# A change to a kernel

A Trainium2 kernel in raw Bass. Each change is traced through the code before it is run; then its result is given, and at the end why.

## The inputs

From the reference program:

~~~python
kernel_name = 'mk_xattn_ffn_d1_seqx_r4_3b9cda'
~~~

The reference program's inputs, by name, type and shape:

~~~text
x: float32 [8, 256, 512]
ctx_2048: float32 [8, 256, 512]
mask_Bx1x2048_fk1: float32 [8, 1, 512]
L0_xattn_Wq: float32 [256, 256]
L0_xattn_bq: float32 [256]
L0_xattn_Wk: float32 [256, 256]
L0_xattn_bk: float32 [256]
L0_xattn_Wv: float32 [256, 256]
L0_xattn_bv: float32 [256]
L0_ffn_router_w: float32 [8, 512]
L0_ffn_shared_gate: float32 [352, 512]
L0_ffn_shared_up: float32 [352, 512]
L0_ffn_shared_down: float32 [512, 352]
L0_ffn_w_gate: float32 [8, 352, 512]
L0_ffn_w_up: float32 [8, 352, 512]
L0_ffn_w_down: float32 [8, 512, 352]
~~~

## The kernel

This version passes the check below. Parts that the changes do not touch are left out, as marked.

~~~python
import concourse.bass as bass
from concourse import mybir
from contextlib import ExitStack
F32 = mybir.dt.float32
BF = mybir.dt.bfloat16
U32 = mybir.dt.uint32
I32 = mybir.dt.int32
ALU = mybir.AluOpType
ACT = mybir.ActivationFunctionType
AX = mybir.AxisListType
B = 8
T = 512
NU = 16
NG = 32
NE = 8
NTILE = 39
NP = 20
NPRE = 3
NX = 105
NK = 108
QP = (0, 0, 1, 1, 0, 2)
KP = (0, 1, 0, 1, 2, 0)
SP = (0, .4, 2.0, 2.8)
STP = (.8, 1.2, 1.6, 2.4)
AVP = 3.2
IW = (128, 128, 96)
class Queue:
    def __init__(self):
        self.items = []
    def at(self, when, emit):
        self.items.append((when, len(self.items), emit))
    def run(self, eng):
        for _, _, emit in sorted(self.items, key=lambda x: x[:2]):
            emit(eng)
class Chain:
    def __init__(self, sem):
        self.sem, self.n = sem, 0
    def step(self, eng, ins):
        ins.then_inc(self.sem, 1)
        self.n += 1
        eng.wait_ge(self.sem, self.n)
def xattn_moe(nc, x, ctx, mask, maskc, wqkv, bqk, bv, sg, su, sd, we, out):
    prt = nc.dram_tensor("scr_parts", (NU, 2, 128, 3, T), BF, kind="Internal").ap()
    auxq = nc.dram_tensor("scr_auxq", (B, 9, T), BF, kind="Internal").ap()
    auxk = nc.dram_tensor("scr_auxk", (B, 12, T), BF, kind="Internal").ap()
    sums = nc.dram_tensor("scr_sums", (NU, 8, T), F32, kind="Internal").ap()
    recs = nc.dram_tensor("scr_recs", (NU, 128, 32), F32, kind="Internal").ap()
    xs = nc.dram_tensor("scr_xs", (256 * NP, T), BF, kind="Internal").ap()
    ys = nc.dram_tensor("scr_ys", (128 * NTILE, T), BF, kind="Internal").ap()
    stack = ExitStack()
    with stack:
        def sb(name, shape, dt):
            return stack.enter_context(nc.sbuf_tensor(name, shape, dt))
        def sem(name):
            return stack.enter_context(nc.semaphore(name))
        X = sb("X", [128, 16, T], F32)
        ident = sb("ident", [128, 128], F32)
        identb = sb("identb", [128, 128], BF)
        SW = sb("SW", [128, 4384], F32)
        sgw = SW[:, 0:1440].rearrange("p (k i) -> p k i", k=4)
        suw = SW[:, 1440:2848].rearrange("p (k i) -> p k i", k=4)
        sdw = SW[:, 2848:4384].rearrange("p (k i) -> p k i", k=3)
        YB0 = sb("YB0", [128, 8, T], BF)
        BIG = sb("BIG", [128, 8, 4352], BF)
        big = BIG[:, :, :].rearrange("p e n -> p (e n)")
        QK = big[:, 0:24576].rearrange("p (a b c d) -> p a b c d", a=3, b=2, c=8)
        late = big[:, 24576:34816].bitcast(F32)
        VT = late[:, 0:4096].rearrange("p (a b c d) -> p a b c d", a=2, b=4, c=16)
        FB = late[:, 4096:5120].rearrange("p (a t) -> p a t", a=2)
        E = sb("E", [128, 4, 4, T], F32)
        CT = sb("CT", [128, 2, 2, T], F32)
        XN = sb("XN", [128, 2, 2, T], F32)
        WP = sb("WP", [128, 3072], F32)
        WQ = WP[:, 0:1536].rearrange("p (a b c) -> p a b c", a=3, b=2)
        PT = WP[:, 1536:3072].bitcast(BF).rearrange("p (a b c) -> p a b c", a=2, b=3)
        ML = sb("ML", [128, 2, 4, T], F32)
        MB, U, A = ML[:, 0, 0:2, :], ML[:, 0, 2:4, :], ML[:, 1, 0:2, :]
        RB, T1 = ML[:, 1, 2, :], ML[:, 1, 3, :]
        bvB = sb("bvB", [128, 256], F32)
        bqkc = sb("bqkc", [128, 4], F32)
        smc = sb("smc", [128, 32], F32)
        TM = sb("TM", [128, B, 32], F32)
        zero = sb("zero", [128, 1], F32)
        mhalf = sb("mhalf", [128, 4], F32)
        MX = sb("MX", [128, 2, 16], F32)
        NR = sb("NR", [128, 16], F32)
        NMP = sb("NMP", [128, 2, 4, 12], BF)
        NT = sb("NT", [12, T], BF)
        SM = sb("SM", [128, 32], F32)
        RC = sb("RC", [128, 32], F32)
        ST6 = sb("ST6", [128, 4, 6], F32)
        MV = sb("MV", [128, 4, 2], F32)
        VE = sb("VE", [128, 4], F32)
        R0 = sb("R0", [128, 4], F32)
        RT = sb("RT", [128, 4], F32)
        RR = sb("RR", [128, 2, 4], F32)
        NMR = sb("NMR", [128, 2, 4], F32)
        iotai = sb("iotai", [128, NTILE], I32)
        iotaf = sb("iotaf", [128, NTILE], F32)
        rev8 = sb("rev8", [128, 8], F32)
        M8 = sb("M8", [128, 16, 2], F32)
        SL = sb("SL", [128, 2, 16], U32)
        ET = sb("ET", [128, NTILE], I32)
        PS = stack.enter_context(nc.psum_tensor("PS", [128, 8, T], F32))
        AVB, MIS = 6, 7
        misb = PS[0:12, MIS, :].bitcast(BF)
        qkf = QK[:, :, :, :, :].rearrange("p a b c d -> p (a b c d)")
        ef = E[:, :, :, :].rearrange("p a b c -> p (a b c)")
        MK = ef[:, 1536:1568]
        Z = ef[:, 1568:1664].rearrange("p (k t) -> p k t", k=3)
        ZP = ef[:, 1664:1808].bitcast(BF).rearrange("p (r k t) -> p r k t", r=3, k=3)
        yT = [E[:, b, :, :] for b in range(4)]
        TH = WP[:, 2048:3072].rearrange("p (a n) -> p a n", a=2)
        Y = [CT[:, :, :, :].rearrange("p a b n -> p (a b) n"), XN[:, :, :, :].rearrange("p a b n -> p (a b) n")]
        YBF = [YB0[:, 0:4, :], YB0[:, 4:8, :]] + [ML[:, 0, 2 * i:2 * i + 2, :].rearrange("p a t -> p (a t)").bitcast(BF)
                                                  .rearrange("p (a t) -> p a t", a=4) for i in range(2)]
        HS = WP[:, 0:2048].rearrange("p (r a n) -> p r a n", r=2, a=2)
        HS2 = ML[:, 1, :, :]
        H2 = (3, 0, 1, 2)
        at = [2944]
        def table(shape, dt=F32, rows=128):
            n = 1
            for k in shape:
                n *= k
            v = late[0:rows, at[0]:at[0] + n]
            at[0] += n
            if dt is not F32:
                v = v.bitcast(dt)
            return v if len(shape) == 1 else v.rearrange("p (a b) -> p a b", a=shape[0])
        LG = table([T], rows=8)
        LT, LE = table([4, 8]), table([4, 8])
        LM, LS = table([4]), table([4])
        EQ = table([4, 8])
        OH = [table([16, 8]), table([16, 8])]
        MM, PF, TT, S0, S1, PO = (table([16, 8]) for _ in range(6))
        CM = late[:, at[0] - 512:at[0] - 512 + 8 * NTILE].rearrange("p (a b) -> p a b", b=8)
        NI = table([8], I32)
        TC, I0, I1, BX = (table([8]) for _ in range(4))
        SF = table([16])
        EF = table([NTILE])
        tri, ones = table([128]), table([128])
        rv = rev8[:, :].rearrange("p (o a) -> p o a", o=1).broadcast_to([128, 4, 8])
        cf = CT[:, :, :, :].rearrange("p a b n -> p (a b n)").bitcast(BF)
        xf = XN[:, :, :, :].rearrange("p a b n -> p (a b n)").bitcast(BF)
        XS = [cf[:, 1024 * i:1024 * i + 1024].rearrange("p (a n) -> p a n", a=2) for i in range(2)]
        XT = [cf[:, 2048 + 1024 * i:3072 + 1024 * i].rearrange("p (k n) -> p k n", k=4) for i in range(2)]
        YS = [xf[:, 1024 * i:1024 * i + 1024].rearrange("p (a n) -> p a n", a=2) for i in range(2)]
        HT = [xf[:, 2048 + 768 * i:2816 + 768 * i].rearrange("p (k n) -> p k n", k=3) for i in range(2)]
        HE = E[:, 2, 0, 0:384].bitcast(BF).rearrange("p (a n) -> p a n", a=2)
        GB = E[:, 0, 0:4, :].rearrange("p a t -> p (a t)").bitcast(BF).rearrange("p (a t) -> p a t", a=8)
        def qb(u):
            return (u % 3 - 1) % 3
        s = {n: sem(n) for n in (
            "we", "fill", "fz", "tr", "M", "rt", "sc", "yb", "xt", "xte", "g2", "th2", "h2", "d2", "de2", "ga", "hp", "ht", "hte",
            "w1", "w2", "tm", "fr0", "fr1", "pt0", "pt1",
            "w", "sw", "msk", "ax", "axw", "id", "vt1", "cst", "S", "mx", "nm", "nmt", "nmc", "ST", "ex", "av",
            "ave", "mm", "me", "qk", "vv", "vs", "fr", "pt", "sr", "rc", "rw", "rb", "a", "lnA", "lnP", "lnB", "xn",
            "dch", "pch", "ach", "gu", "te", "th", "h", "lg", "dn", "de", "ba", "y", "le", "rx", "out", "c1")}
        s_x = [sem(f"x{i}") for i in range(B)]
        s_ct = [sem(f"ct{i}") for i in range(2)]
        s_mb = [sem(f"mb{i}") for i in range(2)]
        s_pw = [sem(f"pw{i}") for i in range(2)]
        s_ld = [sem(f"ld{i}") for i in range(3)]
        s_nl = [sem(f"nl{i}") for i in range(2)]
        s_u = [sem(f"u{i}") for i in range(2)]
        s_ys = [sem(f"ys{i}") for i in range(2)]
        s_xs = [sem(f"xs{i}") for i in range(2)]
        s_g = [sem(f"gth{i}") for i in range(8)]
        pe, act, dve, pool, sp = (Queue() for _ in range(5))
        dch, pch = Chain(s["dch"]), Chain(s["pch"])
        uses = []
        for w in range(NU):
            uses += [(w - 3 + 8.6 / 32, ("q", w)), (w - 3 + 16.6 / 32, ("k", w)), (w - 2 + 28.6 / 32, ("v", w))]
        for g in range(NG):
            uses.append(((g // 2 - 1 + 24.5 / 32) if g % 2 == 0 else (g // 2 + 4.5 / 32), ("n", g)))
        uses.sort()
        mi = {name: i for i, (_, name) in enumerate(uses)}
        mt = {name: t for t, name in uses}
        def load_x(b):
            return lambda e: e.dma_start(X[:, 2 * b:2 * b + 2, :], x[b].rearrange("(o p) t -> p o t", p=128))\
                .then_inc(s_x[b], 16)
        def load_source(e, b):
            e.dma_start(CT[:, b % 2, :, :], ctx[b].rearrange("(o p) t -> p o t", p=128)).then_inc(s_ct[b % 2], 16)
        def load_mask(e, b):
            e.dma_start(MB[:, b % 2, :], mask[b:b + 1, :].broadcast_to([128, T])).then_inc(s_mb[b % 2], 16)
        def load_one(e):
            load_x(1)(e)
            load_source(e, 1)
            load_mask(e, 1)
        def sp_setup(e):
            e.dma_start(MK[:, :], mask.rearrange("b (c t) -> (b c) t", t=32)).then_inc(s["msk"], 16)
            load_x(0)(e)
            e.dma_start(WQ[:, 0, :, :], wqkv[:, 0]).then_inc(s["w"], 16)
            e.dma_start(bqkc[:, :], bqk).then_inc(s["w"], 16)
            load_source(e, 0)
            e.dma_start(WQ[:, 1, :, :], wqkv[:, 1]).then_inc(s["w1"], 16)
            load_mask(e, 0)
            load_one(e)
            e.wait_ge(s["ax"], 1)
            for r, (p, k) in enumerate([(0, 0), (1, 0), (2, 0)] + [(p, 1) for p in QP]):
                e.dma_start(auxq[:, r, :].rearrange("b (c t) -> b c t", t=32), ZP[:, p, k, :]).then_inc(s["axw"], 16)
            for r, p in enumerate(KP):
                e.dma_start(auxk[:, 3 + r, :].rearrange("b (c t) -> b c t", t=32), ZP[:, p, 2, :])\
                    .then_inc(s["axw"], 16)
            e.dma_start(auxk[:, 0:3, :].rearrange("b r t -> b (r t)"), ef[0:8, 0:768].bitcast(BF))\
                .then_inc(s["axw"], 16)
            e.dma_start(auxk[:, 9:12, :].rearrange("b r t -> b (r t)"), ef[0:8, 768:1536].bitcast(BF))\
                .then_inc(s["axw"], 16)
            e.dma_start(WQ[:, 2, :, :], wqkv[:, 2]).then_inc(s["w2"], 16)
            e.dma_start(bvB[:, :], bv.broadcast_to([128, 256])).then_inc(s["cst"], 16)
            e.dma_start(smc[:, :], maskc).then_inc(s["cst"], 16)
        def fill_slots(i):
            def f(e):
                if i == 0:
                    e.wait_ge(s["fz"], 1)
                e.dma_start(xs[256 * i:256 * i + 256].rearrange("(a p) t -> p a t", p=128), YB0[:, 0:2, :])\
                    .then_inc(s["fill"], 16)
            return f
        for i in range(NP):
            sp.at(3.27 + .5 * i, fill_slots(i))
        def load_tm(e):
            m8 = mask.rearrange("b (c t) -> b c t", t=32)
            for b in range(B):
                e.dma_start(TM[:, b, :], m8[b:b + 1].broadcast_to([8, 16, 32])).then_inc(s["tm"], 16)
        sp.at(0.01, load_tm)
        for b in range(2, B):
            sp.at(2 * b - 6 + .02, load_x(b))
        def load_shared(e):
            e.dma_start(SW[:, 0:1440], sg).then_inc(s["sw"], 16)
            e.dma_start(SW[:, 1440:2848], su).then_inc(s["sw"], 16)
            e.dma_start(SW[:, 2848:4384], sd).then_inc(s["sw"], 16)
        sp.at(10.02, load_shared)
        sp.at(-20, sp_setup)
        def load_expert(i):
            def emit(e):
                e.dma_start(BIG[:, i, :], we[i]).then_inc(s["we"], 16)
            return emit
        def pool_setup(e):
            e.memset(mhalf[:, :], -0.5)
            e.memset(zero[:, :], 0.0)
            e.memset(YB0[:, 0:2, :], 0.0).then_inc(s["fz"], 1)
            e.memset(ident[:, :], 0.0).then_inc(s["id"], 1)
            e.wait_ge(s["id"], 1)
            e.affine_select(out=ident[:, :], in_=ident[:, :], compare_op=ALU.not_equal, fill=1.0, base=0,
                            pattern=[[-1, 128]], channel_multiplier=1).then_inc(s["id"], 1)
            e.memset(identb[:, :], 0.0).then_inc(s["id"], 1)
            e.wait_ge(s["id"], 3)
            e.affine_select(out=identb[:, :], in_=identb[:, :], compare_op=ALU.not_equal, fill=1.0, base=0,
                            pattern=[[-1, 128]], channel_multiplier=1).then_inc(s["id"], 1)
            e.iota(iotai[:, :], [[1, NTILE]], base=0, channel_multiplier=0).then_inc(s["id"], 1)
            e.wait_ge(s["id"], 5)
            e.tensor_copy(iotaf[:, :], iotai[:, :]).then_inc(s["id"], 1)
            e.wait_ge(s["id"], 6)
            e.tensor_scalar(rev8[:, :], iotaf[:, 0:8], -1.0, 8.0, ALU.mult, ALU.add).then_inc(s["id"], 1)
        pool.at(-20, pool_setup)
        def dve_setup(e):
            e.memset(VT[:, :, :, :, :], 1.0).then_inc(s["vt1"], 1)
        dve.at(-10.5, dve_setup)
        def dve_aux(e):
            e.memset(ef[0:8, 0:768].bitcast(BF), -1000.0)
            e.memset(ef[0:8, 768:1536].bitcast(BF), 1.0)
            e.wait_ge(s["msk"], 16)
            e.tensor_scalar(Z[:, 0, :], MK[:, :], -1.0, -1000.0, ALU.add, ALU.mult)
            e.tensor_scalar(Z[:, 1, :], MK[:, :], 1.0, None, ALU.mult)
            dch.step(e, e.tensor_scalar(Z[:, 2, :], MK[:, :], -1.0, 1000000.0, ALU.add, ALU.mult))
            dch.step(e, e.tensor_copy(ZP[:, 0, :, :], Z[:, :, :]))
            dch.step(e, e.tensor_tensor(Z[:, :, :], Z[:, :, :], ZP[:, 0, :, :], ALU.subtract))
            dch.step(e, e.tensor_copy(ZP[:, 1, :, :], Z[:, :, :]))
            e.tensor_tensor(ZP[:, 2, :, :], Z[:, :, :], ZP[:, 1, :, :], ALU.subtract).then_inc(s["ax"], 1)
        dve.at(-15, dve_aux)
        def norm(n, tA, tP, tB, tN):
            k = 2 if n < 8 else 4
            x0 = 2 * n if n < 8 else 4 * (n - 8)
            def stage_a(e):
                if n < 8:
                    e.wait_ge(s_x[n], 16)
                else:
                    e.wait_ge(s["a"], 4 * (n - 7))
                if n:
                    e.wait_ge(s["lnB"], n)
                for i in range(k):
                    dch.step(e, e.bn_stats(ST6[:, i, :], X[:, x0 + i, :]))
                for i in range(k):
                    ins = e.bn_aggr(MV[:, i, :], ST6[:, i, :])
                dch.step(e, ins)
                e.tensor_scalar(VE[:, 0:k], MV[:, 0:k, 1], 1e-5, None, ALU.add).then_inc(s["lnA"], 1)
            def stage_p(e):
                e.wait_ge(s["lnA"], n + 1)
                if n:
                    e.wait_ge(s["lnB"], n)
                e.tensor_tensor(R0[:, 0:k], VE[:, 0:k], mhalf[:, 0:k], ALU.pow).then_inc(s["lnP"], 1)
            def stage_b(e):
                e.wait_ge(s["lnP"], n + 1)
                if n >= 2:
                    e.wait_ge(s["xn"], n - 1)
                r, t, rr = R0[:, 0:k], RT[:, 0:k], RR[:, n % 2, 0:k]
                dch.step(e, e.tensor_tensor(t, r, r, ALU.mult))
                dch.step(e, e.tensor_tensor(t, t, VE[:, 0:k], ALU.mult))
                dch.step(e, e.tensor_scalar(t, t, -0.5, 1.5, ALU.mult, ALU.add))
                dch.step(e, e.tensor_tensor(rr, r, t, ALU.mult))
                e.scalar_tensor_tensor(NMR[:, n % 2, 0:k], MV[:, 0:k, 0], -1.0, rr, ALU.mult, ALU.mult)\
                    .then_inc(s["lnB"], 1)
            def normalise(e):
                e.wait_ge(s["lnB"], n + 1)
                if n < 8:
                    if n >= 2:
                        e.wait_ge(s["mm"], mi["q", 2 * n - 3] + 1)
                    dst = XN[:, n % 2, :, :]
                else:
                    if n >= 10:
                        e.wait_ge(s["gu"], tuse[n - 10] + 1)
                        e.wait_ge(s["ba"], n - 9)
                        e.wait_ge(s["yb"], n - 9)
                    else:
                        e.wait_ge(s["mm"], mi["v" if n == 8 else "q", 15] + 1)
                    dst = Y[n % 2]
                for i in range(k):
                    ins = e.activation(dst[:, i, :], X[:, x0 + i, :], ACT.Identity,
                                       bias=NMR[:, n % 2, i:i + 1], scale=RR[:, n % 2, i:i + 1])
                ins.then_inc(s["xn"], 1)
            dve.at(tA, stage_a)
            pool.at(tP, stage_p)
            dve.at(tB, stage_b)
            act.at(tN, normalise)
        def project_qk(w, i):
            b, o = w // 2, w % 2
            name = ("qk"[i], w)
            t0 = mt[name]
            def mm(kt):
                def emit(e):
                    if kt == 0:
                        e.wait_ge(s["me"], mi[name])
                        if i == 0:
                            e.wait_ge(s["xn"], b + 1)
                        else:
                            e.wait_ge(s_ct[b % 2], 16 * (b // 2 + 1))
                        if w == 0:
                            e.wait_ge(s["w1"], 16) if i else e.wait_ge(s["w"], 32)
                    src = XN[:, b % 2, kt, :] if i == 0 else CT[:, b % 2, kt, :]
                    ins = e.matmul(PS[:, MIS, :], WQ[:, i, kt, 128 * o:128 * o + 128], src,
# ... lines 341 to 346 left out
            def evac(e):
                e.wait_ge(s["mm"], mi[name] + 1)
                if w:
                    e.wait_ge(s["fr%d" % i], w)
                if w == 0 and i == 0:
                    e.wait_ge(s["w"], 32)
                    e.activation(bqkc[:, 0:2], bqkc[:, 0:2], ACT.Copy, scale=0.25).then_inc(s["c1"], 1)
                    e.wait_ge(s["c1"], 1)
                e.activation(FB[:, i, :], PS[:, MIS, :], ACT.Identity, bias=bqkc[:, 2 * i + o:2 * i + o + 1],
                             scale=1.0 if i else 0.25)\
                    .then_inc(s["me"], 1)
            act.at(t0 + 5.2 / 32, evac)
            early = i == 0 and w < 2
            t1 = ef[:, 7168:7680] if early else T1[:, :]
            fr, pt = s["fr%d" % i], s["pt%d" % i]
            def split(e):
                chain = dch if early else pch
                e.wait_ge(s["me"], mi[name] + 1)
                e.wait_ge(s_mb[b % 2], 16 * (b // 2 + 1))
                if w == 0:
                    e.wait_ge(s["id"], 7)
                if w:
                    e.wait_ge(pt, w)
                    e.wait_ge(s_pw[i], 16 * w)
                if not early and 2 * w + i > 1:
                    if i:
                        e.wait_ge(s["pt0"], w + 1) if w >= 2 else e.wait_ge(s["pt1"], w)
                    else:
                        e.wait_ge(s["pt1"], w)
                e.tensor_tensor(t1, FB[:, i, :], MB[:, b % 2, :], ALU.mult).then_inc(fr, 1)
                e.wait_ge(fr, w + 1)
                z = zero[:, 0:1].broadcast_to([128, T])
                chain.step(e, e.tensor_tensor(PT[:, i, 0, :], t1, z, ALU.add))
                chain.step(e, e.tensor_tensor(t1, t1, PT[:, i, 0, :], ALU.subtract))
                chain.step(e, e.tensor_tensor(PT[:, i, 1, :], t1, z, ALU.add))
                e.tensor_tensor(PT[:, i, 2, :], t1, PT[:, i, 1, :], ALU.subtract).then_inc(pt, 1)
            (dve if early else pool).at(t0 + 5.5 / 32, split)
            def write(e):
                e.wait_ge(s["pt%d" % i], w + 1)
                e.dma_start(prt[w, i], PT[:, i, :, :]).then_inc(s_pw[i], 16)
            sp.at(t0 + 15 / 32, write)
        def load_unit(w):
            b = w // 2
            def emit(e):
                e.wait_ge(s_pw[0], 16 * (w + 1))
                e.wait_ge(s_pw[1], 16 * (w + 1))
                if w >= 3:
                    e.wait_ge(s["ST"], 16 * (w - 2))
                if w == 0:
                    e.wait_ge(s["axw"], 17 * 16)
                done = s_ld[w % 3]
                for i, parts in ((0, QP), (1, KP)):
                    dst = QK[:, qb(w), i, :, :]
                    src = prt[w, i].rearrange("(h d) r t -> r d h t", d=16)
                    for j in range(6):
                        e.dma_start(dst[16 * j:16 * j + 16], src[parts[j]]).then_inc(done, 16)
                e.dma_start(QK[96:105, qb(w), 0, :, :],
                            auxq[b].rearrange("r (o t) -> r o t", o=1).broadcast_to([9, 8, T])).then_inc(done, 16)
                e.dma_start(QK[96:108, qb(w), 1, :, :],
                            auxk[b].rearrange("r (o t) -> r o t", o=1).broadcast_to([12, 8, T])).then_inc(done, 16)
            sp.at(w - 2 + 1 / 32, emit)
        def project_v(w):
            b, half = w // 2, w % 2
            name = ("v", w)
            t0 = mt[name]
            def mm(j):
                def emit(e):
                    if j == 0:
                        e.wait_ge(s["me"], mi[name])
                        e.wait_ge(s_ct[b % 2], 16 * (b // 2 + 1))
                        if w == 0:
                            e.wait_ge(s["w2"], 16)
                    st = 2 * half + j
                    for kt in range(2):
                        ins = e.matmul(PS[:, MIS, 256 * j:256 * j + 256], CT[:, b % 2, kt, 128 * st:128 * st + 128],
                                       WQ[:, 2, kt, :], start=(kt == 0), stop=(kt == 1))
                    if j == 1:
                        ins.then_inc(s["mm"], 1)
                return emit
            pe.at(t0, mm(0))
            pe.at(t0 + 4 / 32, mm(1))
            def evac(e):
                e.wait_ge(s["mm"], mi[name] + 1)
                if w == 0:
                    e.wait_ge(s["cst"], 32)
                    e.wait_ge(s["vt1"], 1)
                if b >= 2:
                    e.wait_ge(s["av"], 16 * (b - 1))
                for j in range(2):
                    ins = e.tensor_tensor(VT[:, b % 2, 2 * half + j, :, 0:16],
                                          PS[:, MIS, 256 * j:256 * j + 256].rearrange("p (h d) -> p h d", d=16),
                                          bvB[:, :].rearrange("p (h d) -> p h d", d=16), ALU.add)
                    if j == 0:
                        ins.then_inc(s["vv"], 1)
                ins.then_inc(s["me"], 1)
            dve.at(t0 + 5.2 / 32, evac)
            def scale(e):
                e.wait_ge(s["vv"], w + 1)
                e.wait_ge(s["me"], mi[name] + 1)
                for j in range(2):
                    st = 2 * half + j
                    v = VT[:, b % 2, st, :, 0:16]
                    m = smc[:, 4 * b + st:4 * b + st + 1].rearrange("p (a c) -> p a c", a=1).broadcast_to([128, 16, 16])
                    ins = e.tensor_tensor(v, v, m, ALU.mult)
                    ins.then_inc(s["vs"], 1)
            pool.at(t0 + 5.5 / 32, scale)
        def load_ctx(b):
            def emit(e):
                e.wait_ge(s["mm"], mi["v", 2 * b - 3] + 1)
                load_source(e, b)
                e.wait_ge(s["fr0"], 2 * b - 2)
                e.wait_ge(s["fr1"], 2 * b - 2)
                load_mask(e, b)
            sp.at(mt["v", 2 * b - 3] + 4 / 32, emit)
        def scores_max(g):
            u, h0 = g // 2, 4 * (g % 2)
            t0 = g / 2 - 1
            for n in range(16):
                hh, tt = n // 4, n % 4
                N = 16 * g + n
                def mm(e, hh=hh, tt=tt, n=n, N=N):
                    if n == 0 and g % 2 == 0:
                        e.wait_ge(s_ld[u % 3], 14 * 16 * (u // 3 + 1))
                    if N >= 2:
                        e.wait_ge(s["mx"], N - 1)
                    e.matmul(PS[:, N % 2, :], QK[0:NX, qb(u), 0, h0 + hh, 128 * tt:128 * tt + 128],
                             QK[0:NX, qb(u), 1, h0 + hh, :], start=True, stop=True).then_inc(s["S"], 1)
                def mx(e, hh=hh, tt=tt, n=n, N=N):
                    e.wait_ge(s["S"], N + 1)
                    e.tensor_reduce(MX[:, g % 2, 4 * tt + hh:4 * tt + hh + 1], PS[:, N % 2, :], AX.X, ALU.max)\
                        .then_inc(s["mx"], 1)
                pe.at(t0 + (n - n % 4 + SP[n % 4]) / 32, mm)
                dve.at(t0 + (n + .9) / 32, mx)
            def split(e):
                e.wait_ge(s["mx"], 16 * (g + 1))
                if g:
                    e.wait_ge(s["nm"], g)
                else:
                    e.wait_ge(s["ax"], 1)
                if g >= 2:
                    e.wait_ge(s["mm"], mi["n", g - 2] + 1)
                p = NMP[:, g % 2, :, :]
                r = NR[:, :].rearrange("p (t h) -> p t h", t=4)
                dch.step(e, e.tensor_scalar(NR[:, :], MX[:, g % 2, :], -1.0, None, ALU.mult))
                dch.step(e, e.tensor_copy(p[:, :, 0:4], r))
                dch.step(e, e.tensor_tensor(r, r, p[:, :, 0:4], ALU.subtract))
                dch.step(e, e.tensor_copy(p[:, :, 4:8], r))
                e.tensor_tensor(p[:, :, 8:12], r, p[:, :, 4:8], ALU.subtract).then_inc(s["nm"], 1)
            dve.at(t0 + 16.5 / 32, split)
            def turn(e):
                e.wait_ge(s["me"], mi["n", g])
                e.wait_ge(s["nm"], g + 1)
                if g == 0:
                    e.wait_ge(s["id"], 4)
                for tt in range(4):
                    ins = e.transpose(misb[:, 128 * tt:128 * tt + 128], NMP[:, g % 2, tt, :], identb[:, :])
                ins.then_inc(s["mm"], 1)
            pe.at(mt["n", g], turn)
            def evac(e):
                e.wait_ge(s["mm"], mi["n", g] + 1)
                if g:
                    e.wait_ge(s_nl[(g - 1) % 2], 16 * ((g - 1) // 2 + 1))
                e.activation(NT[:, :], misb[:, 0:T], ACT.Copy).then_inc(s["me"], 1)
                e.wait_ge(s["me"], mi["n", g] + 1)
                e.wait_ge(s_ld[u % 3], 14 * 16 * (u // 3 + 1))
                e.dma_start(QK[NX:NK, qb(u), 0, h0:h0 + 4, :], NT[:, :]).then_inc(s_nl[g % 2], 16)
            act.at(mt["n", g] + 1.2 / 32, evac)
        def attend(g):
            u, h0, b = g // 2, 4 * (g % 2), g // 4
            t0 = g / 2
            for st in range(4):
                for hh in range(4):
                    k = 16 * g + 4 * st + hh
                    xi = k // 2
                    def mm(e, st=st, hh=hh, k=k, xi=xi):
                        if st == 0 and hh == 0:
                            e.wait_ge(s_nl[g % 2], 16 * (g // 2 + 1))
                        if k % 2 == 0 and xi >= 2:
                            e.wait_ge(s["ex"], xi - 1)
                        ins = e.matmul(PS[:, 2 + 2 * (xi % 2) + k % 2, :],
                                       QK[0:NK, qb(u), 1, h0 + hh, 128 * st:128 * st + 128],
                                       QK[0:NK, qb(u), 0, h0 + hh, :], start=True, stop=True)
                        if k % 2 == 1:
                            ins.then_inc(s["ST"], 1)
                    pe.at(t0 + (4 * st + STP[hh]) / 32, mm)
                for j in range(2):
                    xi = 8 * g + 2 * st + j
                    def ex(e, st=st, j=j, xi=xi):
                        e.wait_ge(s["ST"], xi + 1)
                        if 4 * g + st >= 4:
                            e.wait_ge(s["av"], 4 * g + st - 3)
                        elif xi == 0:
                            e.wait_ge(s["axw"], 17 * 16)
                        bank = 2 + 2 * (xi % 2)
                        e.activation(E[:, st, 2 * j:2 * j + 2, :], PS[:, bank:bank + 2, :], ACT.Exp)\
                            .then_inc(s["ex"], 1)
                    act.at(t0 + (4 * st + 2 * j + 2) / 32, ex)
                def av(e, st=st):
                    e.wait_ge(s["ex"], 2 * (4 * g + st) + 2)
                    if st == 0:
                        if g:
                            e.wait_ge(s["ave"], g)
                        if g % 4 == 0:
                            e.wait_ge(s["vs"], 4 * (b + 1))
                    for hh in range(4):
                        ins = e.matmul(PS[32 * hh:32 * hh + 32, AVB, :],
                                       VT[:, b % 2, st, 4 * (g % 4) + hh, :], E[:, st, hh, :],
                                       start=(st == 0), stop=(st == 3))
                    ins.then_inc(s["av"], 1)
                pe.at(t0 + (4 * st + 4 + AVP) / 32, av)
            def evac(e):
                e.wait_ge(s["av"], 4 * g + 4)
                if g >= 2:
                    e.wait_ge(s_u[g % 2], 80 * (g // 2))
                e.activation(U[:, g % 2, :], PS[:, AVB, :], ACT.Copy).then_inc(s["ave"], 1)
            act.at(t0 + 20.2 / 32, evac)
            def move(e):
                e.wait_ge(s["ave"], g + 1)
                if g % 2 == 0 and u >= 2:
                    e.wait_ge(s["a"], u - 1)
                if u == 0 and g == 0:
                    e.wait_ge(s["ax"], 1)
                for hh in range(4):
                    r = 64 * (g % 2) + 16 * hh
                    e.dma_start(A[r:r + 16, u % 2, :], U[32 * hh:32 * hh + 16, g % 2, :]).then_inc(s_u[g % 2], 16)
                e.dma_start(sums[u, h0:h0 + 4], U[16:128:32, g % 2, :]).then_inc(s_u[g % 2], 16)
            sp.at(t0 + 21.5 / 32, move)
        def finish_unit(u):
            b, o = u // 2, u % 2
            t0 = u + 1 + 6 / 32
            def read(e):
                e.wait_ge(s_u[0], 80 * (u + 1))
                e.wait_ge(s_u[1], 80 * (u + 1))
                if u:
                    e.wait_ge(s["rc"], u)
                e.dma_start(SM[:, :], sums[u].rearrange("h (c t) -> (h c) t", t=32)).then_inc(s["sr"], 16)
            sp.at(t0 + 3 / 32, read)
            def recip(e):
                e.wait_ge(s["sr"], 16 * (u + 1))
                if u:
                    e.wait_ge(s["rw"], 16 * u)
                if u == 0:
                    e.wait_ge(s["tm"], 16 * B)
                dch.step(e, e.reciprocal(RC[:, :], SM[:, :]))
                e.tensor_tensor(RC[:, :], RC[:, :], TM[:, b, :], ALU.mult).then_inc(s["rc"], 1)
            dve.at(t0 + 14.9 / 32, recip)
            def spread(e):
                e.wait_ge(s["rc"], u + 1)
                e.dma_start(recs[u], RC[:, :]).then_inc(s["rw"], 16)
                e.wait_ge(s["rw"], 16 * (u + 1))
                if u:
                    e.wait_ge(s["a"], u)
                e.dma_start(RB[:, :], recs[u].rearrange("(h o c) t -> h o (c t)", o=1, c=16)
                            .broadcast_to([8, 16, T])).then_inc(s["rb"], 16)
            sp.at(t0 + 16.5 / 32, spread)
            def add(e):
                e.wait_ge(s["rb"], 16 * (u + 1))
                e.wait_ge(s_u[0], 80 * (u + 1))
                e.wait_ge(s_u[1], 80 * (u + 1))
                e.wait_ge(s["xn"], b + 1)
                pch.step(e, e.tensor_tensor(RB[:, :], A[:, u % 2, :], RB[:, :], ALU.mult))
                e.tensor_tensor(X[:, u, :], X[:, u, :], RB[:, :], ALU.add).then_inc(s["a"], 1)
            pool.at(t0 + 24 / 32, add)
        norm(0, -12, -12, -11, -11)
        norm(1, -1.5, -1.45, -1.4, -1.35)
        for b in range(2, B):
            norm(b, 2 * b - 5 + .70, 2 * b - 5 + .75, 2 * b - 4 + .31, 2 * b - 4 + .40)
        for w in range(NU):
            project_qk(w, 0)
            project_qk(w, 1)
            project_v(w)
            load_unit(w)
        for b in range(2, B):
            load_ctx(b)
        for g in range(NG):
            scores_max(g)
            attend(g)
        for u in range(NU):
            finish_unit(u)
        seq = [("T", 0, 0), ("T", 0, 1), ("T", 1, 0), ("G", 0, 2), ("T", 1, 1), ("G", 0, 0), ("T", 2, 0), ("R", 0),
               ("G", 1, 2), ("T", 2, 1), ("T", 3, 0), ("R", 1), ("T", 3, 1), ("G", 2, 2), ("R", 2), ("G", 3, 2), ("R", 3),
               ("G", 0, 1), ("C",), ("G", 1, 0), ("G", 1, 1)]
        seq += [("D", 0, nt) for nt in range(NPRE)] + [("G", 2, 0), ("G", 2, 1), ("G", 3, 0), ("G", 3, 1)]
        last = [("D", blk, nt) for blk in range(4) for nt in range(4)][NPRE:]
        guq = [q for q in seq if q[0] in "TG"]
        gi = {q: i for i, q in enumerate(guq)}
        tq = {q: i for i, q in enumerate([q for q in guq if q[0] == "T"])}
        hq = {q: i for i, q in enumerate([q for q in guq if q[0] == "G"])}
        dq = {q: i for i, q in enumerate([q for q in seq + last if q[0] in "RDC"])}
        ndq = len(dq) - len(last)
        tuse = {blk: gi["T", blk, 1] for blk in range(4)}
        base, dt_ = 17.0, 1 / 32
        tb = base + len(seq) * dt_ + 1
        def when(item):
            if item in last:
                return tb + NP + 2.1 + last.index(item) * 2.5
            if item in (("R", 3), ("C",)):
                return base + (seq.index(item) + 1.2) * dt_
            return base + seq.index(item) * dt_
        def wait_pair(e, q):
            i = gi[q] - 2
            if i >= 0:
                p = guq[i]
                if p[0] == "T":
                    e.wait_ge(s["te"], tq[p] + 1)
                else:
                    e.wait_ge(s["h"], hq[p] + 1)
        def bc(ap, n=4):
            return ap.rearrange("p (a o) -> p a o", o=1).broadcast_to([128, n, 8])
        def turn_block(blk, j):
            item = ("T", blk, j)
            pair = 2 * (gi[item] % 2)
            def mm(e):
                if blk == 0 and j == 0:
                    e.wait_ge(s["mx"], 16 * NG)
                    e.wait_ge(s["ex"], 8 * NG)
                    e.wait_ge(s["ave"], NG)
                    e.wait_ge(s["me"], len(uses))
                wait_pair(e, item)
                e.wait_ge(s["xn"], 8 + blk + 1)
                for k in (2 * j, 2 * j + 1):
                    for nt in range(4):
                        ins = e.transpose(PS[:, pair + k % 2, 128 * nt:128 * nt + 128],
                                          Y[blk % 2][:, nt, 128 * k:128 * k + 128], ident[:, :])
                ins.then_inc(s["gu"], 1)
            pe.at(when(item), mm)
            def evac(e):
                e.wait_ge(s["gu"], gi[item] + 1)
                if blk == 0 and j == 0:
                    e.wait_ge(s["av"], 4 * NG)
                e.activation(yT[blk][:, 2 * j:2 * j + 2, :], PS[:, pair:pair + 2, :], ACT.Copy).then_inc(s["te"], 1)
            act.at(when(item) + .5 * dt_, evac)
        def shared_gate_up(blk, it):
            item = ("G", blk, it)
            pair = 2 * (gi[item] % 2)
            w = IW[it]
            def mm(c, k):
                def f(e):
                    if c == 0 and k == 0:
                        wait_pair(e, item)
                        e.wait_ge(s["te"], 2 * (blk + 1))
                        if blk == 0:
                            e.wait_ge(s["sw"], 48)
                    wide = w + 8 if it == 2 and c == 0 else w
                    ins = e.matmul(PS[0:wide, pair + c, :], (sgw, suw)[c][:, k, 128 * it:128 * it + wide],
                                   yT[blk][:, k, :], start=(k == 0), stop=(k == 3))
                    if c == 1 and k == 3:
                        ins.then_inc(s["gu"], 1)
                return f
            for c in range(2):
                for k in range(4):
                    pe.at(when(item) + (4 * c + k) * dt_ / 10, mm(c, k))
            def tanh(e):
                e.wait_ge(s["gu"], gi[item] + 1)
                if it == 2:
                    if blk:
                        e.wait_ge(s["dn"], dq["R", blk - 1] + 1)
                    else:
                        e.wait_ge(s["av"], 4 * NG)
                    e.activation(LG, PS[96:104, pair, :], ACT.Copy).then_inc(s["lg"], 1)
                if hq[item] >= 2:
                    e.wait_ge(s["h"], hq[item] - 1)
                else:
                    e.wait_ge(s_pw[0], 16 * NU)
                    e.wait_ge(s_pw[1], 16 * NU)
                e.activation(TH[0:w, hq[item] % 2, :], PS[0:w, pair, :], ACT.Tanh, scale=0.5).then_inc(s["th"], 1)
            act.at(when(item) + .5 * dt_, tanh)
            def hidden(e):
                e.wait_ge(s["th"], hq[item] + 1)
                if it == 2:
                    e.wait_ge(s["lg"], blk + 1)
                    if blk == 0:
                        e.wait_ge(s["pt0"], NU)
                        e.wait_ge(s["pt1"], NU)
                    else:
                        e.wait_ge(s["a"], NU - 1 if blk == 1 else NU)
                    dst = HS2[0:w, H2[blk], :]
                else:
                    if blk >= 2:
                        e.wait_ge(s["h"], hq[item])
                        dst = E[0:w, 1, 2 * (blk - 2) + it, :]
                    else:
                        e.wait_ge(s["mm"], len(uses))
                        e.wait_ge(s_pw[0], 16 * NU)
                        dst = HS[0:w, blk, it, :]
                e.scalar_tensor_tensor(dst, TH[0:w, hq[item] % 2, :], 1.0, PS[0:w, pair + 1, :],
                                       ALU.add, ALU.mult).then_inc(s["h"], 1)
            dve.at(when(item) + .7 * dt_, hidden)
        def router(blk):
            item = ("R", blk)
            r = dq[item]
            bank = 4 + r % 4
            t = slice(4 * blk, 4 * blk + 4)
            def mm(e):
                e.wait_ge(s["lg"], blk + 1)
                if r >= 4:
                    e.wait_ge(s["de"], r - 3)
                for nt in range(4):
                    ins = e.transpose(PS[:, bank, 8 * nt:8 * nt + 8], LG[:, 128 * nt:128 * nt + 128],
                                      ident[0:8, 0:8])
                ins.then_inc(s["dn"], 1)
# ... lines 748 to 771 left out
            def ex(e):
                e.wait_ge(s["le"], blk + 1)
                e.activation(LE, LE, ACT.Exp).then_inc(s["rx"], 1)
# ... lines 775 to 779 left out
            def total(e):
                e.tensor_tensor(MM, OH[0], OH[1], ALU.add).then_inc(s["M"], 1)
            dve.at(when(("R", 3)) + .12 * dt_, total)
            def mm(e):
                e.wait_ge(s["M"], 1)
                e.wait_ge(s["tr"], 4)
                if r >= 4:
                    e.wait_ge(s["de"], r - 3)
                m = MM.rearrange("p a b -> p (a b)")
                e.matmul(PS[:, bank, 0:128], tri, m, start=True, stop=True)
                e.matmul(PS[:, bank, 128:256], ones, m, start=True, stop=True).then_inc(s["dn"], 1)
# ... lines 791 to 798 left out
                def running(src, a, b, n):
                    d = 1
                    while d < n:
                        dst = a if src is not a else b
                        e.tensor_copy(dst[:, 0:d], src[:, 0:d])
                        st(e, e.tensor_tensor(dst[:, d:n], src[:, d:n], src[:, 0:n - d], ALU.add))
                        src = dst
                        d *= 2
                    return src
# ... lines 808 to 828 left out
            def scatter(e):
                e.wait_ge(s["rt"], 1)
                e.wait_ge(s["yb"], 4)
                load_expert(7)(e)
                for i in range(16):
                    for c in range(2):
                        e.indirect_dma_start(xs, bass.IndirectOffsetOnAxis(ap=SL[:, c, i:i + 1], axis=0),
                                             YBF[i // 4][:, i % 4, :], None).then_inc(s["sc"], 16)
            pool.at(when(item) + .2 * dt_, scatter)
        def constants(e):
            e.wait_ge(s["av"], 4 * NG)
            e.memset(tri, 1.0).then_inc(s["tr"], 1)
            e.memset(ones, 1.0).then_inc(s["tr"], 1)
            e.wait_ge(s["tr"], 2)
            e.affine_select(out=tri, in_=tri, compare_op=ALU.is_gt, fill=0.0, base=0,
                            pattern=[[1, 128]], channel_multiplier=-1).then_inc(s["tr"], 2)
# ... lines 845 to 866 left out
            def evac(e):
                e.wait_ge(s["dn"], r + 1)
                e.wait_ge(s["ba"], blk + 1)
                acc = X[:, 4 * blk + nt, :]
                e.scalar_tensor_tensor(acc, PS[:, bank, :], 0.5, acc, ALU.mult, ALU.add).then_inc(s["de"], 1)
            dve.at(when(item) + .7 * dt_, evac)
        def add_base(blk):
            def f(e):
                e.wait_ge(s["xn"], 8 + blk + 1)
                for nt in range(4):
                    ins = e.tensor_tensor(X[:, 4 * blk + nt, :], X[:, 4 * blk + nt, :], Y[blk % 2][:, nt, :], ALU.add)
                ins.then_inc(s["ba"], 1)
            return f
        def narrow(blk):
            def f(e):
                e.wait_ge(s["xn"], 8 + blk + 1)
                if blk == 0:
                    e.wait_ge(s["fill"], 16 * NP)
                if blk == 2:
                    e.wait_ge(s["fr0"], NU)
                    e.wait_ge(s["fr1"], NU)
                if blk == 3:
                    e.wait_ge(s["ave"], NG)
                    e.wait_ge(s_u[0], 80 * NU)
                    e.wait_ge(s_u[1], 80 * NU)
                e.activation(YBF[blk], Y[blk % 2], ACT.Copy).then_inc(s["yb"], 1)
# ... lines 893 to 907 left out
        t0 = when(("G", 0, 0))
# ... lines 909 to 917 left out
        def early_expert(i):
            def f(e):
                e.wait_ge(s["ST"], 16 * (14 if i == 0 else 15 if i <= 2 else 16))
                if i >= 5:
                    e.wait_ge(s["av"], 4 * NG)
                load_expert(i)(e)
            return f
# ... lines 925 to 927 left out
        def load_slots(j):
            def f(e):
                if j == 0:
                    e.wait_ge(s["sc"], 16 * 32)
                    e.wait_ge(s["ba"], 3)
                    e.wait_ge(s["yb"], 3)
                    e.wait_ge(s["gu"], tuse[2] + 1)
                if j >= 2:
                    e.wait_ge(s["xt"], j - 1)
                e.dma_start(XS[j % 2], xs[256 * j:256 * j + 256].rearrange("(a p) t -> p a t", p=128))\
                    .then_inc(s_xs[j % 2], 16)
            sp.at(tb + j - 1.5, f)
        def turn_slots(j):
            bank = PS[:, 6, :].bitcast(BF)
            def mm(e):
                e.wait_ge(s_xs[j % 2], 16 * (j // 2 + 1))
                if j == 0:
                    e.wait_ge(s["de"], ndq)
                    e.wait_ge(s["id"], 4)
                else:
                    e.wait_ge(s["xte"], j)
                for k in range(4):
                    for a in range(2):
                        ins = e.transpose(bank[:, 256 * k + 128 * a:256 * k + 128 * a + 128],
                                          XS[j % 2][:, a, 128 * k:128 * k + 128], identb[:, :])
                ins.then_inc(s["xt"], 1)
            pe.at(tb + j - .65, mm)
            def evac(e):
                e.wait_ge(s["xt"], j + 1)
                if j >= 2:
                    e.wait_ge(s["g2"], 2 * (j - 1))
                e.activation(XT[j % 2], bank.rearrange("p (k n) -> p k n", k=4), ACT.Copy).then_inc(s["xte"], 1)
# ... lines 960 to 984 left out
            def tanh(e):
                e.wait_ge(s["g2"], q + 1)
                if q >= 2:
                    e.wait_ge(s["h2"], q - 1)
                else:
                    e.wait_ge(s["h"], len(hq))
                e.activation(TH[:, a, 0:352], PS[:, 2 * a, 0:352], ACT.Tanh, scale=0.5).then_inc(s["th2"], 1)
            act.at(tb + j + .4 * a + .25, tanh)
            def hidden(e):
                if q == 0:
                    e.wait_ge(s["h"], len(hq))
                    e.memset(HE[:, :, 352:384], 0.0).then_inc(s["hp"], 1)
                e.wait_ge(s["th2"], q + 1)
                if q >= 2:
                    e.wait_ge(s["ht"], q - 1)
                e.scalar_tensor_tensor(HE[:, a, 0:352], TH[:, a, 0:352], 1.0, PS[:, 2 * a + 1, 0:352],
                                       ALU.add, ALU.mult).then_inc(s["h2"], 1)
# ... lines 1002 to 1005 left out
            def mm(e):
                if q == 0:
                    e.wait_ge(s["hp"], 1)
                    e.wait_ge(s["de"], ndq)
                else:
                    e.wait_ge(s["hte"], q)
                e.wait_ge(s["h2"], q + 1)
                for k in range(3):
                    ins = e.transpose(bank[:, k, a, :], HE[:, a, 128 * k:128 * k + 128], identb[:, :])
                ins.then_inc(s["ht"], 1)
            pe.at(tb + j + (.9 if a == 0 else 1.1), mm)
            def evac(e):
                e.wait_ge(s["ht"], q + 1)
                if q == 0:
                    e.wait_ge(s["ba"], 4)
                    e.wait_ge(s["yb"], 4)
                    e.wait_ge(s["gu"], tuse[3] + 1)
                if q >= 4:
                    e.wait_ge(s["d2"], q - 3)
                e.activation(HT[j % 2][:, :, 128 * a:128 * a + 128], bank[:, :, a, :], ACT.Copy)\
                    .then_inc(s["hte"], 1)
# ... lines 1027 to 1029 left out
            def mm(e):
                e.wait_ge(s["hte"], r + 1)
                if r >= 2:
                    e.wait_ge(s["de2"], r - 1)
                for it in range(3):
                    ins = e.matmul(PS[:, 4 + a, :], HT[j % 2][:, it, 128 * a:128 * a + 128],
                                   big[:, bass.ds(expert[r] + (2816 + 512 * it), 512)],
                                   start=(it == 0), stop=(it == 2))
                ins.then_inc(s["d2"], 1)
            pe.at(tb + j + 1 + (.2 if a == 0 else .65), mm)
            def evac(e):
                e.wait_ge(s["d2"], r + 1)
                if r == 0:
                    e.wait_ge(s["ba"], 4)
                    e.wait_ge(s["yb"], 4)
                    e.wait_ge(s["gu"], tuse[3] + 1)
                if j >= 2 and a == 0:
                    e.wait_ge(s_ys[j % 2], 16 * (j // 2))
                e.tensor_scalar(YS[j % 2][:, a, :], PS[:, 4 + a, :], 0.5, None, ALU.mult).then_inc(s["de2"], 1)
            dve.at(tb + j + 1 + (.38 if a == 0 else .82), evac)
            if a == 1 or r == NTILE - 1:
                def store(e):
                    e.wait_ge(s["de2"], r + 1)
                    e.dma_start(ys[256 * j:128 * r + 128].rearrange("(a p) t -> p a t", p=128), YS[j % 2][:, 0:a + 1, :])\
                        .then_inc(s_ys[j % 2], 16)
# ... lines 1055 to 1065 left out
            def f(e):
                if n == 0:
                    e.wait_ge(s_ys[0], 8 * NP)
                    e.wait_ge(s_ys[1], 8 * NP)
                    e.wait_ge(s["h"], len(hq))
                if n >= 8:
                    e.wait_ge(s["ga"], n - 7)
                e.indirect_dma_start(GB[:, n % 8, :], None, ys,
                                     bass.IndirectOffsetOnAxis(ap=SL[:, c, i:i + 1], axis=0)).then_inc(s_g[n % 8], 16)
            pool.at(te + n, f)
            def add(e):
                e.wait_ge(s_g[n % 8], 16 * (n // 8 + 1))
                if c == 0:
                    e.wait_ge(s["de"], dq["D", i // 4, i % 4] + 1)
                if c:
                    e.wait_ge(s["ga"], n)
                e.scalar_tensor_tensor(X[:, i, :], GB[:, n % 8, :], M8[:, i, c:c + 1], X[:, i, :],
                                       ALU.mult, ALU.add).then_inc(s["ga"], 1)
            dve.at((when(("D", i // 4, i % 4)) + .5 if i >= NPRE else when(last[0]) + .1 + .1 * i) + .05 * c, add)
            if c:
                def store(e):
                    e.wait_ge(s["ga"], n + 1)
                    e.dma_start(out[i // 2, 128 * (i % 2):128 * (i % 2) + 128, :], X[:, i, :]).then_inc(s["out"], 16)
# ... lines 1089 to 1095 left out
        def _(eng):
            sp.run(eng)
        @block.tensor
        def _(eng):
            pe.run(eng)
        @block.scalar
        def _(eng):
            act.run(eng)
        @block.vector
        def _(eng):
            dve.run(eng)
        @block.gpsimd
        def _(eng):
            pool.run(eng)
def kernel(**inputs):
# ... lines 1111 to 1117 left out
    def rows(w):
        return c(w.T.reshape(-1, 128, w.shape[0]).transpose(1, 0, 2))
    def down(w):
        t = np.zeros((384, w.shape[0]), w.dtype)
        t[:352] = w.T
        return t.reshape(3, 128, w.shape[0]).transpose(1, 0, 2).reshape(128, -1)
# ... lines 1124 to 1139 left out
    args = {n: nc.dram_tensor(f"in_{n}", v.shape, mybir.dt.from_np(v.dtype), kind="ExternalInput").ap()
            for n, v in arrays.items()}
    out = nc.dram_tensor("out_0", (8, 256, 512), F32, kind="ExternalOutput").ap()
# ... lines 1143 to 1146 left out
~~~

## The check

Each version is built for the chip and then run in the instruction-level simulator with its race detector on. The run must end, and the outputs must be finite and agree with the reference within bounds. A version can fail by a data race, a semaphore race, a deadlock, NaN or inf, wrong values, a read of memory that it has not written, or a refusal by the build. The simulator fills memory that was never written with NaN and refuses most reads of bytes that still belong to an earlier tile.

## Change 1, to the kernel above

~~~diff
--- before.py
+++ after.py
@@ -172,7 +172,7 @@
         for w in range(NU):
             uses += [(w - 3 + 8.6 / 32, ("q", w)), (w - 3 + 16.6 / 32, ("k", w)), (w - 2 + 28.6 / 32, ("v", w))]
         for g in range(NG):
-            uses.append(((g // 2 - 1 + 24.5 / 32) if g % 2 == 0 else (g // 2 + 4.5 / 32), ("n", g)))
+            uses.append(((g // 2 - 1 + 20.5 / 32) if g % 2 == 0 else (g // 2 + 2.5 / 32), ("n", g)))
         uses.sort()
         mi = {name: i for i, (_, name) in enumerate(uses)}
         mt = {name: t for t, name in uses}
@@ -513,7 +513,7 @@
             act.at(mt["n", g] + 1.2 / 32, evac)
         def attend(g):
             u, h0, b = g // 2, 4 * (g % 2), g // 4
-            t0 = g / 2
+            t0 = g / 2 - 4 / 32
             for st in range(4):
                 for hh in range(4):
                     k = 16 * g + 4 * st + hh
@@ -573,7 +573,7 @@
             sp.at(t0 + 21.5 / 32, move)
         def finish_unit(u):
             b, o = u // 2, u % 2
-            t0 = u + 1 + 6 / 32
+            t0 = u + 1 + 2 / 32
             def read(e):
                 e.wait_ge(s_u[0], 80 * (u + 1))
                 e.wait_ge(s_u[1], 80 * (u + 1))
~~~

### Trace

1. The hunks.
   - Hunk 1 moves the queue time of use `("n", g)`: even g from `g//2 - 1 + 24.5/32` to `20.5/32`, odd g from `4.5/32` to `2.5/32`. It touches bank `MIS`, `mi`, `mt`, semaphores `mm`, `me`, `s_nl`, and buffer `NT`.
   - Hunk 2 moves all of `attend(g)` 4/32 earlier: banks 2 to 6, `E`, `U`, `A`, and semaphores `ST`, `ex`, `av`, `ave`, `s_u`.
   - Hunk 3 moves `finish_unit` 4/32 earlier: `SM`, `RC`, `RB`, `A`, `X`, and semaphores `sr`, `rc`, `rw`, `rb`, `a`.
   - No shape, wait value or increment changes. `Queue.run` sorts by time, so only the order of instructions on each queue can change.

2. Does hunk 1 change the ranks `mi`? Within a unit the fractions (in 32nds) were n-odd 4.5, q 8.6, k 16.6, n-even 24.5, v 28.6. They are now 2.5, 8.6, 16.6, 20.5, 28.6. The sequence is the same, so every `mi` keeps its value. For the start, the sorted uses are q0, k0, q1, k1, v0, q2, k2, n0, v1: `mi["k",2] = 6` and `mi["n",0] = 7`.

3. Odd g on the tensor queue: `turn` at u + 2.5/32 waits for `nm` and for `me` of the preceding v. `split` sits on the vector queue at u + 0.5/32. The v evacuation is at u - 3.4/32 + 5.2/32 = u + 1.8/32, preceded by `mx` n=0 at 0.9. Its matmuls stand at u - 3.4/32 and u + 0.6/32, ahead of the turn. The n=0 score at u + 0 is also ahead. These orders suit the waits.

4. Even g on the scalar queue: is the evacuation of n still behind the evacuation of k? In `project_qk`, `act.at(t0 + 5.2 / 32, evac)` puts the k evacuation at 16.6 + 5.2 = 21.8 (32nds). In `scores_max`, `act.at(mt["n", g] + 1.2 / 32, evac)` puts the n evacuation at 20.5 + 1.2 = 21.7. It was 25.7. The two items have therefore changed places on the scalar queue, although k still precedes n in `mi`.

5. Whole units for that pair: n of g = 2u lies at u - 1 and k of w at w - 3, so they meet where w = u + 2. For g = 0: k2 at -1 + 16.6/32, its evacuation at -1 + 21.8/32, and the n0 evacuation at -1 + 21.7/32. A middle pair is g = 14 with w = 9. The last pair is g = 26 with w = 15; g = 28 and g = 30 have no k beside them.

6. Do the waits of n0 need the k2 evacuation?
   - The n0 evacuation begins `e.wait_ge(s["mm"], mi["n", g] + 1)`, that is `mm >= 8`.
   - The eighth `mm` increment comes from `turn(0)`, which begins `e.wait_ge(s["me"], mi["n", g])`, that is `me >= 7`.
   - The seven earlier uses q0, k0, q1, k1, v0, q2, k2 each give one `me`, so without k2 the count is 6.
   - The k2 evacuation is the instruction with `.then_inc(s["me"], 1)`, and it is now behind the n0 evacuation on the same queue.

7. Could another increment release either wait? The next v, v1, stands at -1 + 28.6/32, behind `turn(0)` on the tensor queue, and its `mm(0)` waits for `me >= 8`. Its vector evacuation waits for `mm >= 9`. No later use can supply `mm` 8 or `me` 7. The Trainium skill (the PSUM page) says the ScalarE queue is strict FIFO, and a wait issued on that engine's stream holds what follows it. So ScalarE waits for TensorE, and TensorE waits for a ScalarE instruction behind the waiting one. The k2 matmul body is partly left out, but its position does not matter: the cycle exists even if that matmul finishes early.

8. Hunk 2 in brief: the first attend matmul for even g is at u - 3.2/32, after the n evacuation at u - 10.3/32, and for odd g at u + 12.8/32 against 3.7. The relative order within `attend` is unchanged. `av` of g = 4b at 2b + 3.2/32 needs `vs` from pool at 2b + 2.1/32, whose v matmuls end at 2b + 0.6/32. No earlier stop appears there.

9. Hunk 3 in brief: `move` and `read` shift by the same 4/32 (21.5 after attend's t0, and t0 + 3/32), so `read` still follows the `move` of g = 2u + 1 at u + 1 + 1.5/32, being at u + 1 + 5/32. Its data waits on `s_u`, `rc`, `rw` and `a` are unchanged.

10. Weighing: the scalar-queue swap for g = 0 is met first, before the first attention unit, and on every schedule. The forecast is a hang, with ScalarE held at `mm >= 8` and TensorE at `me >= 7`. The remaining moves yield no earlier fault.

Verdict before the run: it deadlocks (chance of passing: 2 in 100).

### Result

The version deadlocked.

~~~text
DeadlockException: Deadlock detected!
simulate(): machine quiescent with 16 timeline(s) still parked — deadlock:
  Core 0: ACT waits for PE, PE waits for ACT.
  Core 0: ACT is stuck at I-7757 (Activation, kernel.py:509): mm (Sem143) is 6 and must be >= 8. PE I-1032 (Matmult, kernel.py:502) wou
~~~

## Trying a fix

Step 6 found it: ACT's line is the g = 0 `evac`, `mm` 6 where 8 is needed; PE's, cut off, is its `turn`. A count of 6 means k2's increment is missing too, its last matmul likely behind `turn`. Even `n` must follow k2's matmuls and evacuation.

~~~diff
--- before.py
+++ after.py
@@ -173,5 +173,5 @@
             uses += [(w - 3 + 8.6 / 32, ("q", w)), (w - 3 + 16.6 / 32, ("k", w)), (w - 2 + 28.6 / 32, ("v", w))]
         for g in range(NG):
-            uses.append(((g // 2 - 1 + 20.5 / 32) if g % 2 == 0 else (g // 2 + 2.5 / 32), ("n", g)))
+            uses.append(((g // 2 - 1 + 22.5 / 32) if g % 2 == 0 else (g // 2 + 2.5 / 32), ("n", g)))
         uses.sort()
         mi = {name: i for i, (_, name) in enumerate(uses)}
~~~

In 32nds, even `turn` at 22.5 now follows the k evacuation's place at 21.8, and its own evacuation lies at 23.7, still ahead of v at 28.6 and of `attend` at 28.8. The ranks in `mi` do not change, and all three moves remain earlier than before the change. The remaining risk is an order against left-out lines, or a fault in the earlier `attend` or `finish_unit` that this stop hid; their printed waits suggest none. Chance of passing: 88 in 100.

The patched version passed the check.

The pass confirms that placing even `n` at 22.5/32 removes the stall under this check; the patched version was not run on a chip. It cures the order and keeps 2/32 of the 4/32 by which the change moved even `n` earlier, giving up the rest. That k2's last matmul stood behind `turn` is inferred from the count of 6, since the lines that place it are left out. The patch moves `turn` together with its evacuation, so the pass does not tell the TensorE order from the ScalarE order. An earlier k time in `uses` is another place, untried. No run tested hunks 2 and 3 alone.

## Why change 1 failed

The rule comes from the code: `Queue.run` emits in sorted order, and a wait holds everything behind it on that engine. An instruction that supplies a counted increment must therefore not stand behind a wait that needs it. Before the change, the even `turn` at 24.5/32 and its evacuation at 25.7/32 kept clear of k's items. A chip would hang too, since the needed increment sits behind the unmet wait; not run.

The trace in hindsight. Step 4 decided it, by comparing the two evacuations on the scalar queue; step 6 closed the cycle, and both hold. Step 7 rested partly on left-out lines: "its position does not matter" holds for the verdict, since the scalar cycle suffices. But a completed k2 matmul would leave `mm` at 7, so the trace misses a likely second inversion on TensorE. The result confirms g = 0 as the first stall. The patched version keeps `2.5 / 32` for odd g, which agrees with step 3.

To carry over. When a use sharing one PSUM bank under counted semaphores is moved in a time-sorted schedule, compare every emitted item of the neighbouring uses, with its own offset, on each engine queue; an unchanged rank in `uses` does not keep the queue order.
